# A change to a kernel

A Trainium2 kernel in raw Bass. Each change is traced through the code before it is run; then its result is given, and at the end why.

## The inputs

From the reference program:

~~~python
kernel_name = 'mk_xattn_ffn_d2_seqx_r4_e7d21c'
~~~

The reference program's inputs, by name, type and shape:

~~~text
x: float32 [4, 1024, 256]
ctx_1024: float32 [4, 154, 256]
mask_Bx1x1xS2_ik0: int32 [4, 1, 1, 154]
L0_xattn_W: float32 [256, 512]
L0_xattn_b: float32 [256]
L0_ffn_Wg: float32 [8, 256]
L0_ffn_W1: float32 [8, 512, 256]
L0_ffn_W2: float32 [8, 256, 512]
L0_ffn_W3: float32 [8, 512, 256]
L1_xattn_W_out: float32 [256, 256]
L1_ffn_w_gate: float32 [768, 256]
L1_ffn_w_up: float32 [768, 256]
L1_ffn_w_down: float32 [256, 768]
~~~

## The kernel

This version passes the check below. Parts that the changes do not touch are left out, as marked.

~~~python
from contextlib import ExitStack
import numpy as np
import concourse.bass as bass
from concourse import mybir
F32 = mybir.dt.float32
F32R = mybir.dt.float32r
BF16 = mybir.dt.bfloat16
I32 = mybir.dt.int32
U32 = mybir.dt.uint32
I16 = mybir.dt.int16
U16 = mybir.dt.uint16
ALU = mybir.AluOpType
ACT = mybir.ActivationFunctionType
AX = mybir.AxisListType
P = 128
B, L, D = 4, 1024, 256
N = B * L
NT = N // P
BT = L // P
DC = D // P
S2 = 154
SR = S2 - P
E, CAP, H = 8, 512, 512
# ... lines 24 to 27 left out
HEADS, HD = 16, 16
HI = 768
HIC = HI // P
DIGITS = 15
QB = 32
EPS = 1e-5
STEP = 4
NS = NT // STEP
C_ID, C_BLK, C_TRI = 0, P, 2 * P
# ... lines 37 to 42 left out
C_ONE = C_TILE + 2 * P
# ... lines 44 to 65 left out
class Chain:
    def __init__(self, eng, sem):
        self.eng, self.sem, self.n = eng, sem, 0
    def step(self, ins):
        ins.then_inc(self.sem, 1)
        self.n += 1
    def wait(self):
        self.eng.wait_ge(self.sem, self.n)
    def link(self, ins):
        self.step(ins)
        self.wait()
# ... lines 77 to 109 left out
def norm_variance(dve, ch, stats, mean, var, tmp):
    ch.link(dve.tensor_tensor(mean, stats[:, :, 1], stats[:, :, 4], ALU.add))
    ch.step(dve.tensor_scalar(mean, mean, 0.5, None, ALU.mult))
    ch.step(dve.tensor_tensor(tmp, stats[:, :, 1], stats[:, :, 4], ALU.subtract))
    ch.link(dve.tensor_tensor(var, stats[:, :, 2], stats[:, :, 5], ALU.add))
    ch.step(dve.tensor_scalar(var, var, 1.0 / D, EPS, ALU.mult, ALU.add))
    ch.link(dve.tensor_tensor(tmp, tmp, tmp, ALU.mult))
    ch.link(dve.scalar_tensor_tensor(var, tmp, 0.25, var, ALU.mult, ALU.add))
def norm_rstd(dve, ch, root, var, rstd, tmp):
    ch.link(dve.reciprocal(rstd, root))
    ch.link(dve.tensor_tensor(tmp, rstd, rstd, ALU.mult))
    ch.link(dve.tensor_tensor(tmp, tmp, var, ALU.mult))
    ch.link(dve.tensor_scalar(tmp, tmp, -0.5, 1.5, ALU.mult, ALU.add))
    ch.link(dve.tensor_tensor(rstd, rstd, tmp, ALU.mult))
def build(nc, a, out):
    with ExitStack() as ctx:
        def sem(name):
            return ctx.enter_context(nc.semaphore(name))
        def sb(stack, name, shape, dt=F32):
            return stack.enter_context(nc.sbuf_tensor(name, shape, dt))
        bank = [ctx.enter_context(nc.psum_tensor(f"bank{i}", [P, 1024], F32)) for i in range(4)]
        x3_dram = nc.dram_tensor("x3_dram", (N, D), F32, kind="Internal").ap()
        x2_dram = nc.dram_tensor("x2_dram", (N, D), F32, kind="Internal").ap()
        row_dram = nc.dram_tensor("row_dram", (N, ROW), F32, kind="Internal").ap()
        def tiles(dram):
            return dram.rearrange("(t p) d -> p t d", p=P)
# ... lines 136 to 145 left out
        ident = cst[:, C_ID:C_ID + P]
        ones = cst[:, C_ONE:C_ONE + P]
        x1 = sb(ctx, "x1", [P, NT, D])
        stats = sb(ctx, "stats", [P, NT, 6])
        mean = sb(ctx, "mean", [P, NT])
        rstd = sb(ctx, "rstd", [P, NT])
        var = sb(ctx, "var", [P, NT])
        root = sb(ctx, "root", [P, NT])
        tmp = sb(ctx, "tmp", [P, NT])
        idx = sb(ctx, "idx", [P, E, CT], U32)
        wupT = sb(ctx, "wupT", [P, DC, HI])
        wgateT = sb(ctx, "wgateT", [P, DC, HI])
        wdownT = sb(ctx, "wdownT", [P, HIC, D])
# ... lines 159 to 163 left out
        xr = sb(resid, "xr", [P, NT, D])
# ... lines 165 to 171 left out
        with ExitStack() as st:
            wx2T = sb(st, "wx2T", [P, DC, D])
            b_bc = sb(st, "b_bc", [P, D])
            ctx_lo = sb(st, "ctx_lo", [P, B, D])
            ctx_hi = sb(st, "ctx_hi", [SR, B, D])
# ... lines 177 to 183 left out
                def _(sp):
                    sp.dma_start(cst[:], a["cst"]).then_inc(cst_in, 16)
                    for b in range(B):
                        sp.dma_start(xr[:, b * BT:(b + 1) * BT, :],
                                     tiles(a["x"])[:, b * BT:(b + 1) * BT, :]).then_inc(x_in[b], 16)
                @block.scalar
                def _(act):
                    act.dma_start(ctx_lo[:], a["ctx"][:, 0:P, :].rearrange("b s d -> s b d")).then_inc(ctx_in, 16)
                    act.dma_start(ctx_hi[:], a["ctx"][:, P:S2, :].rearrange("b s d -> s b d")).then_inc(ctx_in, 16)
                    act.dma_start(wx2T[:], a["wx2T"].rearrange("(c p) e -> p c e", p=P)).then_inc(wx_in, 16)
                    act.dma_start(b_bc[:], a["b"].rearrange("(o d) -> o d", o=1).broadcast_to([P, D])).then_inc(wx_in, 16)
                    act.dma_start(wx1T[:], a["wx1T"].rearrange("(c p) e -> p c e", p=P)).then_inc(wx_in, 16)
                    act.dma_start(wgT[:], a["wgT"].rearrange("(c p) e -> p c e", p=P)).then_inc(wx_in, 16)
                    act.wait_ge(x_stat, NT + 1)
                    act.activation(root[:], var[:], ACT.Sqrt).then_inc(x_root, 1)
                    act.wait_ge(wx_in, 64)
# ... lines 200 to 241 left out
        with nc.Block() as block:
# ... lines 243 to 266 left out
            def _(pe):
                pe.sem_inc(b_t, 2)
                def turned(s, i):
                    pe.wait_ge(b_xn, s * STEP + STEP)
                    pe.wait_ge(b_xnT, s + 1)
                    for k in range(STEP):
                        for c in range(DC):
                            mm = pe.transpose(bank[i][:, (k * DC + c) * P:(k * DC + c + 1) * P],
                                              xn[i][:, k, c * P:(c + 1) * P], ident)
                    mm.then_inc(b_t, 1)
# ... lines 277 to 286 left out
            def _(act):
                act.sem_inc(b_xnT, 2)
                def copied(s, i):
                    act.wait_ge(b_t, s + 3)
                    act.copy(xnT[i][:].rearrange("p k c t -> p (k c t)"), bank[i][:, :]).then_inc(b_xnT, 1)
                act.preload_act_table(ACT.Sqrt)
                paired(act, NS, copied)
                act.wait_ge(b_var, 1)
                act.activation(root[:], var[:], ACT.Sqrt).then_inc(b_root, 1)
            @block.gpsimd
            def _(pool):
                for s in range(NS):
                    t = slice(s * STEP, (s + 1) * STEP)
                    b = s * STEP // BT
                    pool.tensor_tensor(x1[:, t, :], xr[:, t, :], bias[:, b:b + 1, :].broadcast_to([P, STEP, D]),
                                       ALU.add).then_inc(b_pre, 1)
        c_xn, c_t, c_xnT, c_mm, c_sc = (sem(n) for n in ("c_xn", "c_t", "c_xnT", "c_mm", "c_sc"))
        c_row = [sem(f"c_row{i}") for i in range(2)]
        with nc.Block() as block:
# ... lines 306 to 320 left out
            def _(sp):
                for i in range(2):
                    sp.sem_inc(c_row[i], 16)
                def written(s, i):
                    sp.wait_ge(c_xn, s * STEP + STEP)
                    sp.dma_start(tiles(row_dram)[:, bass.ds(s * STEP, STEP), 0:D], xn[i][:]).then_inc(c_row[i], 16)
                paired(sp, NS, written)
                for i in range(2):
                    sp.wait_ge(c_row[i], 16 + 16 * (NS // 2))
            @block.tensor
            def _(pe):
                pe.sem_inc(c_t, 2)
                def turned(s, i):
                    pe.wait_ge(c_xn, s * STEP + STEP)
                    pe.wait_ge(c_xnT, s + 1)
                    for k in range(STEP):
                        for c in range(DC):
                            mm = pe.transpose(bank[i][:, (k * DC + c) * P:(k * DC + c + 1) * P],
                                              xn[i][:, k, c * P:(c + 1) * P], ident)
                    mm.then_inc(c_t, 1)
# ... lines 341 to 350 left out
            def _(act):
                act.sem_inc(c_xnT, 2)
                def copied(s, i):
                    act.wait_ge(c_t, s + 3)
                    act.copy(xnT[i][:].rearrange("p k c t -> p (k c t)"), bank[i][:, :]).then_inc(c_xnT, 1)
                act.preload_act_table(ACT.Exp)
                paired(act, NS, copied)
        with ExitStack() as st:
# ... lines 359 to 379 left out
            wT = sb(st, "wT", [P, NT, E])
            idx32 = sb(st, "idx32", [32, E, 16], U32)
            sgn, cnt0, want, cnt, rowmax, negmax, star, need, sume, rsum = (small[:, i:i + 1] for i in range(10))
            d_dve, d_cnt, d_pe, d_act, d_bits, d_out = (sem(n) for n in ("d_dve", "d_cnt", "d_pe", "d_act", "d_bits", "d_out"))
            d_tot, d_wt, d_idx, d_x1 = sem("d_tot"), sem("d_wt"), sem("d_idx"), sem("d_x1")
# ... lines 385 to 387 left out
            with nc.Block() as block:
                @block.sync
                def _(sp):
                    sp.dma_start(digits[:], a["digits"]).then_inc(d_bits, 16)
                    for b in range(B):
                        t = slice(b * BT, (b + 1) * BT)
                        sp.dma_start(tiles(x2_dram)[:, t, :], x1[:, t, :]).then_inc(d_x1, 16)
                    sp.wait_ge(d_wt, 1)
                    sp.dma_start(tiles(row_dram)[:, :, D:ROW], wT[:]).then_inc(d_out, 16)
# ... lines 397 to 400 left out
                    sp.wait_ge(d_x1, 16 * B)
                @block.vector
                def _(dve):
# ... lines 404 to 473 left out
                    dve.engine_nop().then_inc(d_cnt, 1)
# ... lines 475 to 484 left out
                def _(act):
                    act.wait_ge(d_dve, 12)
                    act.activation(v[:], sg[:], ACT.Exp, bias=negmax).then_inc(d_act, 1)
                @block.tensor
                def _(pe):
# ... lines 490 to 503 left out
                    pe.transpose(bank[2][0:1, 0:P], rowmax, ident).then_inc(d_pe, 1)
                    pe.wait_ge(d_cnt, CB + 3)
                    pe.matmul(bank[2][:, 512:512 + E], ones[0:1, :], emax[:], start=True, stop=True).then_inc(d_pe, 1)
# ... lines 507 to 517 left out
                            for j in range(SEG):
                                n = (k * E + e) * SEG + j
                                mm = pe.matmul(bank[3][0:32, 512 + e * 32:512 + (e + 1) * 32], hot_hi[:, n, :],
                                               hot_lo[:, n, :, :].rearrange("p n l -> p (n l)"),
                                               start=(k + j == 0), stop=(k == 1 and j == SEG - 1))
# ... lines 523 to 531 stand in the diff
            wmax = sb(st, "wmax", [P, NW // QB])
            winv = sb(st, "winv", [P, NW // QB])
            w1 = [sb(st, f"w1_{i}", [P, DC, H]) for i in range(2)]
            w3 = [sb(st, f"w3_{i}", [P, DC, H]) for i in range(2)]
            w2 = [sb(st, f"w2_{i}", [P, HC, D]) for i in range(2)]
# ... lines 537 to 542 left out
            e_idx, e_xT, e_xc, e_h, e_gate, e_hT, e_y, e_yw, e_put = (
                sem(n) for n in ("e_idx", "e_xT", "e_xc", "e_h", "e_gate", "e_hT", "e_y", "e_yw", "e_put"))
            e_free = sem("e_free")
            e_go = sem("e_go")
            e_got = [sem(f"e_got{i}") for i in range(2)]
            e_w = [sem(f"e_w{i}") for i in range(2)]
            with nc.Block() as block:
                @block.sync
                def _(sp):
                    def weights(e, i):
                        sp.wait_ge(e_y, e + 1)
                        sp.dma_start(w1[i][:], a["w1T"][bass.ds(e, 1)].rearrange("o (c p) h -> p (o c) h", p=P)).then_inc(e_w[i], 16)
                        sp.dma_start(w3[i][:], a["w3T"][bass.ds(e, 1)].rearrange("o (c p) h -> p (o c) h", p=P)).then_inc(e_w[i], 16)
                        sp.dma_start(w2[i][:], a["w2T"][bass.ds(e, 1)].rearrange("o (c p) d -> p (o c) d", p=P)).then_inc(e_w[i], 16)
                    paired(sp, E, weights)
# ... lines 558 to 610 left out
                def _(act):
                    act.sem_inc(e_xc, 1)
                    def copied(e, i):
                        act.wait_ge(e_xT, e + 3)
                        act.copy(xgT[i][:].rearrange("p c t -> p (c t)"), bank[0][:, :]).then_inc(e_xc, 1)
# ... lines 616 to 623 left out
                    at = 0
# ... lines 625 to 632 left out
                def _(pe):
                    pe.sem_inc(e_xT, 2)
                    pe.sem_inc(e_y, 2)
                    def turned(e, i):
                        pe.wait_ge(e_got[i], e * (8 * CT) + (16 * CT - 8 * CT * i))
                        pe.wait_ge(e_xc, e + 1)
                        for c in range(DC):
                            for k in range(CT):
                                mm = pe.transpose(bank[0][:, c * CAP + k * P:c * CAP + (k + 1) * P],
                                                  xg[i][:, k, c * P:(c + 1) * P], ident)
                        mm.then_inc(e_xT, 1)
                    def ffn(e, i, more):
# ... lines 645 to 653 left out
                        if more:
                            turned(e + 1, 1 - i)
# ... lines 656 to 658 left out
                            for c in range(HC):
                                mm = pe.matmul(bank[3][:, k * D:(k + 1) * D], hT[:, c, k * P:(k + 1) * P], w2[i][:, c, :],
                                               start=(c == 0), stop=(c == HC - 1))
                        mm.then_inc(e_y, 1)
# ... lines 663 to 716 stand in the diff
            G, GH = 4, 4
            RR = GH * SR
            SW = 64
            PR = HEADS // 2
# ... lines 721 to 727 stand in the diff
            sc_lo, sc_rr = sb(st, "sc_lo", [P, B]), sb(st, "sc_rr", [RR, B])
            bi_lo, bi_rr, bi_hi = sb(st, "bi_lo", [P, B]), sb(st, "bi_rr", [RR, B]), sb(st, "bi_hi", [SR, B])
            anyv = sb(st, "anyv", [P, B])
            kx = [sb(st, f"kx{n}", [n, HEADS, SW], F32R) for n in (P, SR)]
            kxb = [sb(st, f"kxb{n}", [n, HEADS, MW], BF16) for n in (P, SR)]
            K = [sb(st, f"K{i}", [P, PR, 2, P], F32R) for i in range(2)]
            Kr = [sb(st, f"Kr{i}", [P, PR, RR], F32R) for i in range(2)]
            Kb = [sb(st, f"Kb{i}", [P, G, GH, S2], BF16) for i in range(2)]
            V = [sb(st, f"V{i}", [P, PR, 2, 2 * HD]) for i in range(2)]
            Vr = [sb(st, f"Vr{i}", [RR, G, GH, HD]) for i in range(2)]
# ... lines 738 to 757 stand in the diff
            units = G * (GH + 1)
            NKX, NKE = 12, 12
# ... lines 760 to 808 stand in the diff
                    for b in range(2):
                        bb = i * 2 + b
                        for r in range(2):
                            s = bb * 2 + r
# ... lines 813 to 815 left out
            with nc.Block() as block:
                @block.sync
                def _(sp):
                    def tails(b, i, at):
                        sp.wait_ge(g_done, b + 1)
                        for h in range(GH):
                            sp.dma_start(Vr[i][h * SR:(h + 1) * SR, :, h, :],
                                         a["ctx"][bass.ds(at, 1), P:S2, :].rearrange("o s (g h d) -> (o s) g h d", g=G, h=GH)[:, :, h, :]
                                         ).then_inc(g_vr[i], 16)
                    blocks(sp, lambda: tails(0, 0, 0), tails, lambda s, b, r, nx: None)
                    sp.wait_ge(g_vr[0], 16 * GH * 3)
                    sp.wait_ge(g_vr[1], 16 * GH * 2)
                @block.gpsimd
                def _(pool):
                    def keys(b, i, at):
                        pool.wait_ge(g_kt, b + 1)
                        pool.wait_ge(g_done, b + 1)
                        pool.sem_inc(g_go, 1)
                        for n, (c, bi) in enumerate(((ctx_lo, bi_lo), (ctx_hi, bi_hi))):
                            k = c[:, bass.ds(at, 1), :].rearrange("p o (h d) -> p (o h) d", d=HD)
                            pool.tensor_copy(kx[n][:, :, 0:HD], k).then_inc(g_kx, 1)
                            pool.tensor_copy(kx[n][:, :, HD:2 * HD], k).then_inc(g_kx, 1)
                            pool.tensor_copy(kxb[n][:, :, 0:HD], k).then_inc(g_kx, 1)
                            pool.tensor_copy(kxb[n][:, :, HD:HD + 1], bi[:, bass.ds(at, 1)].unsqueeze(1).broadcast_to([bi.shape[0], HEADS, 1])).then_inc(g_kx, 1)
                            pool.wait_ge(g_kx, b * NKX + n * 5 + 1)
                            pool.sem_inc(g_go, 1)
                            pool.tensor_tensor(kx[n][:, :, 2 * HD:3 * HD], k, kx[n][:, :, 0:HD].bitcast(F32), ALU.subtract).then_inc(g_kx, 1)
                        for h in range(2):
                            pool.tensor_copy(V[i][:, :, h, h * HD:(h + 1) * HD],
                                             ctx_lo[:, bass.ds(at, 1), :].rearrange("p o (n h d) -> p (o n) h d", h=2, d=HD)[:, :, h, :]).then_inc(g_kx, 1)
# ... lines 846 to 856 stand in the diff
                    def body(s, b, r, nx):
                        pool.wait_ge(g_tf, s * QT + QT)
                        split(s + 1)
                    blocks(pool, first, keys, body)
                @block.vector
                def _(dve):
                    def keys(b, i, at):
                        for n, col in enumerate((sc_lo, bi_lo, sc_rr, bi_rr)):
                            rows = P if n < 2 else RR
                            dve.wait_ge(g_done, b + 1)
                            dve.tensor_copy(mcol[i][0:rows, n:n + 1], col[:, bass.ds(at, 1)]).then_inc(g_mc, 1)
                        dve.wait_ge(g_kt, b + 2)
                        for t, src in enumerate((TB, MX)):
                            src = src[:].rearrange("p (n s) -> p n s", n=4)
                            for h in range(2):
                                rows = slice(h * SW, (h + 1) * SW)
                                dve.tensor_copy(K[i][rows, 4 * t:4 * t + 4, h, :], src[rows, :, 0:P]).then_inc(g_K, 1)
                                for o in range(2):
                                    at_ = (o * 2 + h) * SR
                                    dve.tensor_copy(Kr[i][rows, :, :].rearrange("p (t n o) r -> p t n o r", t=2, o=2)[:, t, :, o, at_:at_ + SR],
                                                    src[rows, :, :].rearrange("p (n o) s -> p n o s", o=2)[:, :, o, P:S2]).then_inc(g_K, 1)
# ... lines 878 to 884 stand in the diff
                                                  mean[:, bass.ds(t, 1)], rstd[:, bass.ds(t, 1)], ALU.subtract, ALU.mult).then_inc(done, 1)
                    def maximum(n, m):
                        dve.wait_ge(g_mx, n * 16 + m + 1)
                        k, g = m // G, m % G
# ... lines 889 to 897 stand in the diff
                        dve.reciprocal(d, d).then_inc(g_n, 1)
                        dve.wait_ge(g_n, s * 16 + h * 8 + k * 2 + 2)
                        dve.tensor_tensor(attT[h][:, k * P:(k + 1) * P], o, d, ALU.mult).then_inc(g_n, 1)
                    def first():
                        dve.sem_inc(g_red, 2)
# ... lines 903 to 916 stand in the diff
                        queries(n, nx)
                        for m in range(16):
                            maximum(n, m)
                            if m >= 8 and m % 2 == 0:
# ... lines 921 to 927 stand in the diff
                        dve.wait_ge(g_x3, s + 2)
                        for k in range(QT):
                            dve.bn_stats(stats[:, s * QT + k, :], xr[:, s * QT + k, :]).then_inc(g_st, 1)
                    blocks(dve, first, keys, body)
                @block.scalar
                def _(act):
                    act.preload_act_table(ACT.Exp)
                    def cast(n):
                        act.wait_ge(g_tb, n + 1)
                        act.copy(qTb[:].rearrange("p k g t -> p (k g t)"), TB[:].bitcast(BF16)).then_inc(g_qTb, 1)
                    def keys(b, i, at):
                        act.wait_ge(g_kt, b + 2)
                        act.wait_ge(g_done, b + 1)
                        for h in range(GH):
                            rows = slice(h * MW, (h + 1) * MW)
                            act.copy(Kb[i][rows, :, h, :], SP_[rows, 0:G * S2 // 2].bitcast(BF16).rearrange("p (g s) -> p g s", g=G)).then_inc(g_Kb, 1)
# ... lines 944 to 952 stand in the diff
                        act.sem_inc(g_p, 2)
                        act.sem_inc(g_ob, 1)
                        keys(0, 0, 0)
                        cast(0)
                        turned(0)
                    def body(s, b, r, nx):
                        if r == 0:
                            act.wait_ge(g_mc, s * 2 + 4)
                        for n in range(units):
                            h = n % (GH + 1)
                            act.wait_ge(g_s, s * units + n + 1)
                            act.wait_ge(g_pv, s * units + n + 1)
                            rows, at = (P, 0) if h < GH else (RR, 2)
                            act.activation(pr[n % 2][0:rows, :], SP_[0:rows, (n % 2) * half:(n % 2 + 1) * half], ACT.Exp,
                                           bias=mcol[b][0:rows, at + 1:at + 2], scale=mcol[b][0:rows, at:at + 1]).then_inc(g_p, 1)
# ... lines 968 to 975 left out
                def _(pe):
                    def keys(b, i, at):
                        pe.wait_ge(g_kx, b * NKX + NKX)
                        for n in range(PR):
                            dst = (TB, MX)[n // 4][:].bitcast(F32R)[:, (n % 4) * 256:(n % 4) * 256 + S2]
# ... lines 981 to 983 left out
                        for g in range(G):
                            dst = SP_[:, g * S2 // 2:(g + 1) * S2 // 2].bitcast(BF16)
                            four = [t[:, g * GH:(g + 1) * GH, :].rearrange("p h w -> p (h w)") for t in kxb]
                            pe.transpose(dst[:, 0:P], four[0], identb[:])
                            mm = pe.transpose(dst[:, P:S2], four[1], identb[0:SR, 0:SR])
                        mm.then_inc(g_kt, 1)
                    def turn_bf16(n):
                        pe.wait_ge(g_qb, n * QT + QT)
                        for k in range(QT):
                            for g in range(G):
                                mm = pe.transpose(TB[:].bitcast(BF16)[:, (k * G + g) * P:(k * G + g + 1) * P],
                                                  qb[:, k, g * GH:(g + 1) * GH, :].rearrange("p h w -> p (h w)"), identb[:])
                        mm.then_inc(g_tb, 1)
                    def maximum(n, i, m):
                        k, g = m // G, m % G
                        if m == 0:
                            pe.wait_ge(g_qTb, n + 1)
                        pe.wait_ge(g_red, n * 16 + m + 1)
                        for u in range(2):
                            mm = pe.matmul((MX, TB)[m % 2][:, u * half:u * half + 2 * S2], qTb[:, k, g, :],
                                           Kb[i][:, g, u * 2:u * 2 + 2, :].rearrange("p h s -> p (h s)"), start=True, stop=True)
                        mm.then_inc(g_mx, 1)
                    def turn(n):
                        pe.wait_ge(g_qx, n * 3 + 4)
# ... lines 1008 to 1014 stand in the diff
                            mm.then_inc(g_tf, 1)
                    def first():
                        pe.sem_inc(g_kt, 1)
                        pe.sem_inc(g_done, 2)
                        pe.sem_inc(g_pv, 2)
# ... lines 1020 to 1026 left out
                    def body(s, b, r, nx):
                        def score(n):
                            g, h = n // (GH + 1), n % (GH + 1)
                            pe.wait_ge(g_p, s * units + n + 1)
                            dst = SP_[:, (n % 2) * half:(n % 2 + 1) * half]
                            if h < GH:
                                at = g * GH + ORDER[h]
                                mm = pe.matmul(dst, K[b][:, at // 2, at % 2, :], qT[:, at // 2, :, :].rearrange("p k t -> p (k t)"),
                                               start=True, stop=True)
                            else:
                                for o in range(2):
                                    mm = pe.matmul(dst[0:RR, :], Kr[b][:, 2 * g + o, :], qT[:, 2 * g + o, :, :].rearrange("p k t -> p (k t)"),
                                                   start=(o == 0), stop=(o == 1))
                            mm.then_inc(g_s, 1)
                        def values(n):
                            g, h = n // (GH + 1), n % (GH + 1)
                            pe.wait_ge(g_p, s * units + n + 3)
                            if n == 0:
                                pe.wait_ge(g_x3, s + 1)
                            if n % (units // 2) == 0:
                                pe.wait_ge(g_ob, s * 2 + n // (units // 2) + 1)
                            if h < GH:
                                at = g * GH + ORDER[h]
                                rows = slice(at % 8 // 2 * 32, at % 8 // 2 * 32 + 32)
                                for o, w in enumerate((V[b][:, at // 2, at % 2, :], ones2[:, at % 2, :])):
                                    mm = pe.matmul(OO[rows, o * half:(o + 1) * half], w, pr[n % 2][:, :], start=(at % 2 == 0), stop=False,
                                                   skip_group_check=True)
                            else:
                                rows = slice(g % 2 * 64, g % 2 * 64 + 64)
                                for o, w in enumerate((Vr[b][:, g, :, :].rearrange("r h d -> r (h d)"), tailones[:])):
# ... lines 1057 to 1064 stand in the diff
                            pe.wait_ge(g_Kb, s * 2 + 6)
                        score(0)
                        for n in range(units):
                            if n == TURN_AT:
                                if r == 1:
# ... lines 1070 to 1077 left out
                        for k in range(QT):
                            pe.wait_ge(g_n, s * 16 + k * 2 + 11)
                            for c in range(DC):
                                mm = pe.matmul(OO[:, k * D:(k + 1) * D], attT[c][:, k * P:(k + 1) * P], woT[:, c, :],
                                               start=(c == 0), stop=(c == DC - 1))
                        mm.then_inc(g_pj, 1)
# ... lines 1084 to 1091 stand in the diff
        MAGIC = 1.5 * 2.0 ** 23
        xqT = x1[:].rearrange("p t d -> p (t d)").rearrange("p (c t) -> p c t", c=DC)
        with ExitStack() as st:
            xn = sb(st, "hxn", [P, NT, D])
            xq = [sb(st, f"xq{i}", [P, STEP, D]) for i in range(2)]
            h_x3, h_dve, h_var, h_root, h_xn, h_am, h_pe, h_xq, h_t, h_xqT = (
                sem("h_" + n) for n in "x3 dve var root xn am pe xq t xqT".split())
            with nc.Block() as block:
                @block.sync
                def _(sp):
                    for b in range(B):
                        t = slice(b * BT, (b + 1) * BT)
                        sp.dma_start(tiles(x3_dram)[:, t, :], xr[:, t, :]).then_inc(h_x3, 16)
                    sp.wait_ge(h_x3, 16 * B)
                @block.vector
                def _(dve):
                    ch = Chain(dve, h_dve)
                    norm_variance(dve, ch, stats, mean[:], var[:], tmp[:])
                    dve.engine_nop().then_inc(h_var, 1)
                    dve.wait_ge(h_root, 1)
                    norm_rstd(dve, ch, root[:], var[:], rstd[:], tmp[:])
                    def largest(s, i):
                        for k in range(STEP):
                            t = s * STEP + k
                            dve.tensor_scalar(xn[:, t, :], xr[:, t, :], mean[:, bass.ds(t, 1)], rstd[:, bass.ds(t, 1)],
                                              ALU.subtract, ALU.mult).then_inc(h_xn, 1)
# ... lines 1118 to 1131 left out
                def _(act):
                    act.preload_act_table(ACT.Sqrt)
                    act.wait_ge(h_var, 1)
                    act.activation(root[:], var[:], ACT.Sqrt).then_inc(h_root, 1)
                    act.sem_inc(h_xqT, 2)
                    def rounded(s, i):
                        act.wait_ge(h_t, s + 3)
                        act.activation(xqT[:, :, bass.ds(s * STEP * P, STEP * P)], bank[i][:].rearrange("p (c t) -> p c t", c=DC),
                                       ACT.Copy, bias=-MAGIC).then_inc(h_xqT, 1)
                    paired(act, NS, rounded)
                @block.tensor
                def _(pe):
                    spread_max(pe, h_dve, h_pe, 13)
                    pe.sem_inc(h_t, 2)
                    def turned(s, i):
                        pe.wait_ge(h_xq, s + 1)
                        pe.wait_ge(h_xqT, s + 1)
                        for k in range(STEP):
                            for c in range(DC):
                                mm = pe.transpose(bank[i][:, (c * STEP + k) * P:(c * STEP + k + 1) * P],
                                                  xq[i][:, k, c * P:(c + 1) * P], ident)
                        mm.then_inc(h_t, 1)
                    paired(pe, NS, turned)
# ... lines 1155 to 1163 left out
        u_mm, u_f, u_am, u_dve, u_pe, u_q = (sem("u_" + n) for n in "mm f am dve pe q".split())
        with nc.Block() as block:
# ... lines 1166 to 1197 left out
            def _(dve):
# ... lines 1199 to 1203 left out
                def scaled(base, turned, at):
                    dve.wait_ge(u_am, base + NC)
                    global_max(dve, ch, NC, u_pe, turned)
                    dve.wait_ge(u_pe, turned + 2)
# ... lines 1208 to 1221 left out
        with ExitStack() as st:
# ... lines 1223 to 1228 left out
            k_gq, k_sg, k_sq, k_g, k_am, k_dve, k_pe, k_go = (sem("k_" + n) for n in "gq sg sq g am dve pe go".split())
# ... lines 1230 to 1306 left out
                def _(pe):
                    spread_max(pe, k_dve, k_pe, 1)
                    spread_max(pe, k_dve, k_pe, 1 + 1 + 5 + 1)
        upst.close()
        with ExitStack() as st:
            OW = HIC * TB_
            xtmp = x1[:].rearrange("p t d -> p (t d)")
            oi = [xtmp[:, i * OW // 2:(i + 1) * OW // 2].bitcast(I16).rearrange("p (c t) -> p c t", c=HIC) for i in range(2)]
            x3, y = ([xtmp[:, OW + (2 * n + i) * STEP * D:OW + (2 * n + i + 1) * STEP * D].rearrange("p (k d) -> p k d", k=STEP)
# ... lines 1316 to 1355 left out
                def _(act):
                    def integers(s, i):
                        act.wait_ge(m_l, s + 1)
                        act.sem_inc(m_go, 1)
                        act.activation(oi[i], fb[:, :, bass.ds(s * TB_, TB_)], ACT.Copy, scale=qs[:, 9:10]).then_inc(m_i, 1)
                        act.wait_ge(m_i, s + 1)
                        act.wait_ge(m_mm, s + 1)
                        act.copy(oh[i][:], oi[i]).then_inc(m_h, 1)
                    paired(act, NB_, integers)
# ... lines 1365 to 1383 left out
def kernel(x, ctx_1024, mask_Bx1x1xS2_ik0, L0_xattn_W, L0_xattn_b, L0_ffn_Wg, L0_ffn_W1, L0_ffn_W2, L0_ffn_W3,
# ... lines 1385 to 1387 left out
    def turned(w):
        return np.ascontiguousarray(np.swapaxes(np.asarray(w), -1, -2))
# ... lines 1390 to 1409 left out
~~~

## The check

Each version is built for the chip and then run in the instruction-level simulator with its race detector on. The run must end, and the outputs must be finite and agree with the reference within bounds. A version can fail by a data race, a semaphore race, a deadlock, NaN or inf, wrong values, a read of memory that it has not written, or a refusal by the build. The simulator fills memory that was never written with NaN and refuses most reads of bytes that still belong to an earlier tile. The race detector takes semaphore waits and drains, with what follows from them, as order. Queue order serves between TensorE's matmuls and transposes, except in the row-tile case below; on another engine it does not order a compute instruction's write after an earlier compute instruction's read, whatever the distance. It also counts as data races, when nothing orders them, two engines on one PSUM bank and 32-partition quadrant, reads included; two matmuls from different row tiles of one tiling mode into one bank and quadrant; and two Pool instructions in which different Q7 cores both read or both write the same 16 partitions, the cores being counted from each operand's start partition. A wait on an engine's compute instruction covers its earlier compute instructions. Most reads of SBUF or PSUM bytes last written under another tensor's name are refused, padding included.

## Change 1, to the kernel above

~~~diff
--- before.py
+++ after.py
@@ -523,9 +523,8 @@
                     mm.then_inc(d_pe, 1)
         l0.close()
         NW = 2 * HIC * D + DC * HI
-        quant = ctx.enter_context(ExitStack())
-        wn = sb(quant, "wn", [P, NW])
-        wblk = wn[:].rearrange("p (n q) -> p n q", q=QB)
+        wn = x1[:].rearrange("p t d -> p (t d)")[:, 0:NW]
+        wblk = wn.rearrange("p (n q) -> p n q", q=QB)
         f_w, f_dve = sem("f_w"), sem("f_dve")
         with ExitStack() as st:
             wi = sb(st, "wi", [P, NW], I16)
@@ -663,54 +662,6 @@
                     turned(0, 0)
                     chained(pe, E, ffn)
         with ExitStack() as st:
-            f_in = [sem(f"f_in{b}") for b in range(B)]
-            f_norm, f_st, f_root, f_var, f_cp, f_wt = (sem(n) for n in ("f_norm", "f_st", "f_root", "f_var", "f_cp", "f_wt"))
-            with nc.Block() as block:
-                @block.sync
-                def _(sp):
-                    for b in range(B):
-                        t = slice(b * BT, (b + 1) * BT)
-                        sp.dma_start(xr[:, t, :], tiles(x2_dram)[:, t, :]).then_inc(f_in[b], 16)
-                @block.scalar
-                def _(act):
-                    for i, wT in enumerate((wupT, wgateT)):
-                        for c in range(DC):
-                            act.wait_ge(f_wt, i * DC + c + 1)
-                            act.copy(wT[:, c, :], bank[i * DC + c][:, 0:HI]).then_inc(f_cp, 1)
-                    for g in range(2):
-                        act.wait_ge(f_wt, 2 * DC + g + 1)
-                        act.copy(wdownT[:, g * 3:g * 3 + 3, :], bank[g][:, 0:3 * D].rearrange("p (c d) -> p c d", c=3)).then_inc(f_cp, 1)
-                    act.wait_ge(f_var, 1)
-                    act.activation(root[:], var[:], ACT.Sqrt).then_inc(f_root, 1)
-                @block.vector
-                def _(dve):
-                    ch = Chain(dve, f_norm)
-                    for b in range(B):
-                        dve.wait_ge(f_in[b], 16)
-                        for t in range(b * BT, (b + 1) * BT):
-                            dve.bn_stats(stats[:, t, :], xr[:, t, :]).then_inc(f_st, 1)
-                    dve.wait_ge(f_st, NT)
-                    norm_variance(dve, ch, stats, mean[:], var[:], tmp[:])
-                    dve.engine_nop().then_inc(f_var, 1)
-                    dve.wait_ge(f_root, 1)
-                    norm_rstd(dve, ch, root[:], var[:], rstd[:], tmp[:])
-                @block.tensor
-                def _(pe):
-                    for i in range(2):
-                        for c in range(DC):
-                            for n in range(HIC):
-                                w = wn[:, i * HIC * D + n * D + c * P:i * HIC * D + n * D + (c + 1) * P]
-                                mm = pe.transpose(bank[i * DC + c][:, n * P:(n + 1) * P], w, ident)
-                            mm.then_inc(f_wt, 1)
-                    pe.wait_ge(f_cp, 2 * DC)
-                    for g in range(2):
-                        for c in range(3):
-                            for n in range(DC):
-                                at = 2 * HIC * D + n * HI + (g * 3 + c) * P
-                                mm = pe.transpose(bank[g][:, c * D + n * P:c * D + (n + 1) * P], wn[:, at:at + P], ident)
-                        mm.then_inc(f_wt, 1)
-        quant.close()
-        with ExitStack() as st:
             QT = 4
             QN = QT * P
             NQ = N // QN
@@ -721,7 +672,14 @@
             MROW = 3 * HD
             MW = 32
             woT = sb(st, "woT", [P, DC, D])
-            ctx_lo = sb(st, "actx_lo", [P, B, D])
+            free = x1[:].rearrange("p t d -> p (t d)")
+            def place(at, n):
+                return free[:, at * QN:(at + n) * QN]
+            pr = [place(i, 1) for i in range(2)]
+            ob = [place(2 + 2 * i, 2) for i in range(2)]
+            attT = [place(6 + i, 1) for i in range(2)]
+            q = place(8, 2).rearrange("p (t h d) -> p t h d", t=QT, h=HEADS)
+            ctx_lo = place(10, 2).rearrange("p (b d) -> p b d", b=B)
             ctx_hi = sb(st, "actx_hi", [SR, B, D])
             mk_lo, mk_rr, mk_hi = sb(st, "mk_lo", [P, B], I32), sb(st, "mk_rr", [RR, B], I32), sb(st, "mk_hi", [SR, B], I32)
             va_lo, va_rr, va_hi = sb(st, "va_lo", [P, B]), sb(st, "va_rr", [RR, B]), sb(st, "va_hi", [SR, B])
@@ -738,20 +696,16 @@
             mcol = [sb(st, f"mcol{i}", [P, 4]) for i in range(2)]
             ones2 = sb(st, "ones2", [P, 2, 2 * HD])
             tailones = sb(st, "tailones", [RR, GH * HD])
-            q = sb(st, "q", [P, QT, HEADS, HD])
             qb = sb(st, "qb", [P, QT, HEADS, MW], BF16)
             qx = sb(st, "qx", [P, QT, HEADS, SW], F32R)
             qTb = sb(st, "qTb", [P, QT, G, P], BF16)
             qT = sb(st, "qT", [P, PR, QT, P], F32R)
-            pr = [sb(st, f"pr{i}", [P, QN]) for i in range(2)]
-            ob = [sb(st, f"ob{i}", [P, 2 * QN]) for i in range(2)]
-            attT = [sb(st, f"attT{i}", [P, QN]) for i in range(2)]
             identb = sb(st, "identb", [P, P], BF16)
             identr = sb(st, "identr", [P, P], F32R)
             g_in, g_dve, g_mk, g_any, g_pool, g_set = (sem(n) for n in ("g_in", "g_dve", "g_mk", "g_any", "g_pool", "g_set"))
-            (g_q, g_qb, g_qx, g_tb, g_qTb, g_mx, g_red, g_tf, g_qTa, g_qTd, g_s, g_p, g_pv, g_n, g_pj, g_x3, g_kx, g_kt,
+            (g_q, g_qb, g_qx, g_tb, g_qTb, g_mx, g_red, g_tf, g_qTa, g_s, g_p, g_pv, g_n, g_pj, g_x3, g_kx, g_kt,
              g_K, g_Kb, g_mc, g_done, g_go, g_ob, g_st) = (sem("g_" + n) for n in (
-                "q qb qx tb qTb mx red tf qTa qTd s p pv n pj x3 kx kt K Kb mc done go ob st".split()))
+                "q qb qx tb qTb mx red tf qTa s p pv n pj x3 kx kt K Kb mc done go ob st".split()))
             g_vr = [sem(f"g_vr{i}") for i in range(2)]
             TB, MX, SP_, OO = bank
             half = 512
@@ -760,49 +714,88 @@
             ORDER = (0, 2, 1, 3)
             TURN_AT = 2
             MAX_AT = 4
+            f_in = [sem(f"f_in{b}") for b in range(B)]
+            f_norm, f_st, f_root, f_var, f_cp, f_wt = (sem(n) for n in ("f_norm", "f_st", "f_root", "f_var", "f_cp", "f_wt"))
             with nc.Block() as block:
                 @block.sync
                 def _(sp):
-                    sp.dma_start(ctx_lo[:], a["ctx"][:, 0:P, :].rearrange("b s d -> s b d")).then_inc(g_in, 16)
-                    sp.dma_start(ctx_hi[:], a["ctx"][:, P:S2, :].rearrange("b s d -> s b d")).then_inc(g_in, 16)
-                    sp.dma_start(woT[:], a["woT"].rearrange("(c p) e -> p c e", p=P)).then_inc(g_in, 16)
-                    sp.dma_start(tailones[:], a["tail"]).then_inc(g_in, 16)
-                    sp.dma_start(mk_lo[:], a["maskT"][0:P, :]).then_inc(g_mk, 16)
-                    sp.dma_start(mk_hi[:], a["maskT"][P:S2, :]).then_inc(g_mk, 16)
+                    for b in range(B):
+                        t = slice(b * BT, (b + 1) * BT)
+                        sp.dma_start(xr[:, t, :], tiles(x2_dram)[:, t, :]).then_inc(f_in[b], 16)
+                @block.scalar
+                def _(act):
+                    act.dma_start(ctx_lo, a["ctx"][:, 0:P, :].rearrange("b s d -> s b d")).then_inc(g_in, 16)
+                    act.dma_start(ctx_hi[:], a["ctx"][:, P:S2, :].rearrange("b s d -> s b d")).then_inc(g_in, 16)
+                    act.dma_start(woT[:], a["woT"].rearrange("(c p) e -> p c e", p=P)).then_inc(g_in, 16)
+                    act.dma_start(tailones[:], a["tail"]).then_inc(g_in, 16)
+                    act.dma_start(mk_lo[:], a["maskT"][0:P, :]).then_inc(g_mk, 16)
+                    act.dma_start(mk_hi[:], a["maskT"][P:S2, :]).then_inc(g_mk, 16)
                     for h in range(GH):
-                        sp.dma_start(mk_rr[h * SR:(h + 1) * SR, :], a["maskT"][P:S2, :]).then_inc(g_mk, 16)
-                    sp.wait_ge(g_in, 64)
+                        act.dma_start(mk_rr[h * SR:(h + 1) * SR, :], a["maskT"][P:S2, :]).then_inc(g_mk, 16)
+                    for i, wT in enumerate((wupT, wgateT)):
+                        for c in range(DC):
+                            act.wait_ge(f_wt, i * DC + c + 1)
+                            act.copy(wT[:, c, :], bank[i * DC + c][:, 0:HI]).then_inc(f_cp, 1)
+                    for g in range(2):
+                        act.wait_ge(f_wt, 2 * DC + g + 1)
+                        act.copy(wdownT[:, g * 3:g * 3 + 3, :], bank[g][:, 0:3 * D].rearrange("p (c d) -> p c d", c=3)).then_inc(f_cp, 1)
+                    act.wait_ge(f_var, 1)
+                    act.activation(root[:], var[:], ACT.Sqrt).then_inc(f_root, 1)
+                    act.wait_ge(g_in, 64)
+                @block.vector
+                def _(dve):
+                    ch_a = Chain(dve, g_dve)
+                    dve.wait_ge(g_mk, 16 * 6)
+                    for m, va in ((mk_lo, va_lo), (mk_hi, va_hi), (mk_rr, va_rr)):
+                        ch_a.step(dve.tensor_scalar(va[:], m[:], 0.0, None, ALU.not_equal))
+                    ch_a.step(dve.tensor_copy(identb[:], ident))
+                    ch_a.step(dve.tensor_copy(identr[:], ident))
+                    ch = Chain(dve, f_norm)
+                    for b in range(B):
+                        dve.wait_ge(f_in[b], 16)
+                        for t in range(b * BT, (b + 1) * BT):
+                            dve.bn_stats(stats[:, t, :], xr[:, t, :]).then_inc(f_st, 1)
+                    dve.wait_ge(f_st, NT)
+                    norm_variance(dve, ch, stats, mean[:], var[:], tmp[:])
+                    dve.engine_nop().then_inc(f_var, 1)
+                    dve.wait_ge(f_root, 1)
+                    norm_rstd(dve, ch, root[:], var[:], rstd[:], tmp[:])
+                    dve.wait_ge(g_any, 1)
+                    ch_a.link(dve.tensor_scalar(anyv[:], TB[:, 1000:1000 + B], 0.0, None, ALU.is_gt))
+                    for va, bi, n in ((va_lo, bi_lo, P), (va_hi, bi_hi, SR), (va_rr, bi_rr, RR)):
+                        ch_a.link(dve.tensor_tensor(bi[:], va[:], anyv[0:n, :], ALU.subtract))
+                        ch_a.link(dve.tensor_scalar(bi[:], bi[:], 1e20, None, ALU.mult))
+                    for va, s_ in ((va_lo, sc_lo), (va_rr, sc_rr)):
+                        ch_a.link(dve.tensor_scalar(s_[:], va[:], 1.0 / 16, None, ALU.mult))
+                    dve.wait_ge(g_pool, 17)
+                    for t in kx:
+                        ch_a.step(dve.tensor_copy(t[:, :, MROW:MROW + 1], ones[0:t.shape[0], 0:HEADS].unsqueeze(2)))
+                    ch_a.step(dve.memset(qb[:, :, :, HD:HD + 1], 1.0))
+                    for h in range(2):
+                        ch_a.step(dve.memset(ones2[:, h, h * HD:(h + 1) * HD], 1.0))
+                    ch_a.wait()
+                @block.tensor
+                def _(pe):
+                    for i in range(2):
+                        for c in range(DC):
+                            for n in range(HIC):
+                                w = wn[:, i * HIC * D + n * D + c * P:i * HIC * D + n * D + (c + 1) * P]
+                                mm = pe.transpose(bank[i * DC + c][:, n * P:(n + 1) * P], w, ident)
+                            mm.then_inc(f_wt, 1)
+                    pe.wait_ge(f_cp, 2 * DC)
+                    for g in range(2):
+                        for c in range(3):
+                            for n in range(DC):
+                                at = 2 * HIC * D + n * HI + (g * 3 + c) * P
+                                mm = pe.transpose(bank[g][:, c * D + n * P:c * D + (n + 1) * P], wn[:, at:at + P], ident)
+                        mm.then_inc(f_wt, 1)
+                    pe.wait_ge(g_dve, 3)
+                    pe.matmul(TB[:, 1000:1000 + B], ones, va_lo[:], start=True, stop=False)
+                    pe.matmul(TB[:, 1000:1000 + B], ones[0:SR, :], va_hi[:], start=False, stop=True).then_inc(g_any, 1)
                 @block.gpsimd
                 def _(pool):
                     for t in (*K, *Kr, *Kb, *V, *Vr, *kx, *kxb, qx, qb, ones2):
                         pool.memset(t[:].bitcast(F32) if t.dtype == F32R else t[:], 0.0).then_inc(g_pool, 1)
-                @block.vector
-                def _(dve):
-                    ch = Chain(dve, g_dve)
-                    dve.wait_ge(g_mk, 16 * 6)
-                    for m, va in ((mk_lo, va_lo), (mk_hi, va_hi), (mk_rr, va_rr)):
-                        ch.step(dve.tensor_scalar(va[:], m[:], 0.0, None, ALU.not_equal))
-                    ch.step(dve.tensor_copy(identb[:], ident))
-                    ch.step(dve.tensor_copy(identr[:], ident))
-                    dve.wait_ge(g_any, 1)
-                    ch.link(dve.tensor_scalar(anyv[:], TB[:, 0:B], 0.0, None, ALU.is_gt))
-                    for va, bi, n in ((va_lo, bi_lo, P), (va_hi, bi_hi, SR), (va_rr, bi_rr, RR)):
-                        ch.link(dve.tensor_tensor(bi[:], va[:], anyv[0:n, :], ALU.subtract))
-                        ch.link(dve.tensor_scalar(bi[:], bi[:], 1e20, None, ALU.mult))
-                    for va, s_ in ((va_lo, sc_lo), (va_rr, sc_rr)):
-                        ch.link(dve.tensor_scalar(s_[:], va[:], 1.0 / 16, None, ALU.mult))
-                    dve.wait_ge(g_pool, 17)
-                    for t in kx:
-                        ch.step(dve.tensor_copy(t[:, :, MROW:MROW + 1], ones[0:t.shape[0], 0:HEADS].unsqueeze(2)))
-                    ch.step(dve.memset(qb[:, :, :, HD:HD + 1], 1.0))
-                    for h in range(2):
-                        ch.step(dve.memset(ones2[:, h, h * HD:(h + 1) * HD], 1.0))
-                    ch.wait()
-                @block.tensor
-                def _(pe):
-                    pe.wait_ge(g_dve, 3)
-                    pe.matmul(TB[:, 0:B], ones, va_lo[:], start=True, stop=False)
-                    pe.matmul(TB[:, 0:B], ones[0:SR, :], va_hi[:], start=False, stop=True).then_inc(g_any, 1)
             def blocks(eng, first, key_prep, body):
                 first()
                 with eng.Fori(0, B // 2, 1) as i:
@@ -846,11 +839,11 @@
                     def split(n):
                         pool.wait_ge(g_q, n * QT + QT)
                         pool.sem_inc(g_go, 1)
-                        pool.tensor_copy(qx[:, :, :, 0:HD], q[:]).then_inc(g_qx, 1)
-                        pool.tensor_copy(qx[:, :, :, 2 * HD:3 * HD], q[:]).then_inc(g_qx, 1)
+                        pool.tensor_copy(qx[:, :, :, 0:HD], q).then_inc(g_qx, 1)
+                        pool.tensor_copy(qx[:, :, :, 2 * HD:3 * HD], q).then_inc(g_qx, 1)
                         pool.wait_ge(g_qx, n * 3 + 2)
                         pool.sem_inc(g_go, 1)
-                        pool.tensor_tensor(qx[:, :, :, HD:2 * HD], q[:], qx[:, :, :, 0:HD].bitcast(F32), ALU.subtract).then_inc(g_qx, 1)
+                        pool.tensor_tensor(qx[:, :, :, HD:2 * HD], q, qx[:, :, :, 0:HD].bitcast(F32), ALU.subtract).then_inc(g_qx, 1)
                     def first():
                         keys(0, 0, 0)
                         split(0)
@@ -878,7 +871,7 @@
                     def queries(n, at):
                         dve.wait_ge(g_tb, n)
                         dve.wait_ge(g_qx, n * 3 + 1)
-                        for dst, done in ((qb[:, :, :, 0:HD], g_qb), (q[:], g_q)):
+                        for dst, done in ((qb[:, :, :, 0:HD], g_qb), (q, g_q)):
                             for k in range(QT):
                                 t = at * QT + k
                                 dve.tensor_scalar(dst[:, k, :, :], xr[:, bass.ds(t, 1), :].rearrange("p o (h d) -> p (o h) d", d=HD),
@@ -889,9 +882,6 @@
                         dve.tensor_reduce(qx[:, k, g * GH:(g + 1) * GH, MROW].rearrange("p (u h) -> p u h", u=2),
                                           (MX, TB)[m % 2][:].rearrange("p (u x) -> p u x", u=2)[:, :, 0:2 * S2].rearrange("p u (h s) -> p u h s", h=2),
                                           AX.X, ALU.max, negate=True).then_inc(g_red, 1)
-                    def turned(n):
-                        dve.wait_ge(g_tf, n * QT + QT)
-                        dve.tensor_copy(qT[:, :, QT - 1, :], TB[:].rearrange("p (n t) -> p n t", n=PR)).then_inc(g_qTd, 1)
                     def divided(s, h, k):
                         dve.wait_ge(g_ob, s * 2 + h + 2)
                         o, d = (ob[h][:, w * QN + k * P:w * QN + (k + 1) * P] for w in range(2))
@@ -903,14 +893,13 @@
                         dve.sem_inc(g_n, 1)
                         dve.sem_inc(g_x3, 1)
                         dve.sem_inc(g_qx, 1)
-                        for dst, done in ((qb[:, :, :, 0:HD], g_qb), (q[:], g_q)):
+                        for dst, done in ((qb[:, :, :, 0:HD], g_qb), (q, g_q)):
                             for k in range(QT):
                                 dve.tensor_scalar(dst[:, k, :, :], xr[:, k, :].rearrange("p (h d) -> p h d", d=HD),
                                                   mean[:, k:k + 1], rstd[:, k:k + 1], ALU.subtract, ALU.mult).then_inc(done, 1)
                         keys(0, 0, 0)
                         for m in range(16):
                             maximum(0, m)
-                        turned(0)
                     def body(s, b, r, nx):
                         n = s + 1
                         dve.wait_ge(g_x3, s + 1)
@@ -921,7 +910,6 @@
                                 divided(s, 0, (m - 8) // 2)
                         for k in range(QT):
                             divided(s, 1, k)
-                        turned(n)
                         dve.wait_ge(g_pj, s + 1)
                         x = xr[:, bass.ds(s * QT, QT), :]
                         dve.tensor_tensor(x, x, OO[:].rearrange("p (k d) -> p k d", k=QT), ALU.add).then_inc(g_x3, 1)
@@ -944,9 +932,9 @@
                     def outputs(s, h):
                         act.wait_ge(g_pv, s * units + (h + 1) * (units // 2) + 2)
                         act.wait_ge(g_n, s * 16 + h * 8 + 1)
-                        act.copy(ob[h][:], OO[:]).then_inc(g_ob, 1)
+                        act.copy(ob[h], OO[:]).then_inc(g_ob, 1)
                     def turned(n):
-                        for f in range(QT - 1):
+                        for f in range(QT):
                             act.wait_ge(g_tf, n * QT + f + 1)
                             act.copy(qT[:, :, f, :], (MX, TB)[f % 2][:].rearrange("p (n t) -> p n t", n=PR)).then_inc(g_qTa, 1)
                     def first():
@@ -1008,7 +996,7 @@
                         pe.wait_ge(g_red, n * 16 + 18)
                         for f in range(QT):
                             if f >= 2:
-                                pe.wait_ge(g_qTa, n * 3 + f - 1)
+                                pe.wait_ge(g_qTa, n * QT + f - 1)
                             for m in range(PR):
                                 mm = pe.transpose((MX, TB)[f % 2][:].bitcast(F32R)[:, m * P:(m + 1) * P],
                                                   qx[:, f, 2 * m:2 * m + 2, :].rearrange("p h w -> p (h w)"), identr[:])
@@ -1057,8 +1045,7 @@
                                     mm = pe.matmul(OO[rows, o * half:(o + 1) * half], w, pr[n % 2][0:RR, :], start=False, stop=True,
                                                    skip_group_check=True)
                             mm.then_inc(g_pv, 1)
-                        pe.wait_ge(g_qTa, s * 3 + 3)
-                        pe.wait_ge(g_qTd, s + 1)
+                        pe.wait_ge(g_qTa, s * QT + QT)
                         if r == 0:
                             pe.wait_ge(g_vr[b], s * 16 - 32 * b + 64)
                         if r == 1:
@@ -1084,8 +1071,7 @@
                         if r == 1:
                             pe.sem_inc(g_done, 1)
                     def next_keys(b, i, at):
-                        pe.wait_ge(g_qTa, b * 6)
-                        pe.wait_ge(g_qTd, b * 2)
+                        pe.wait_ge(g_qTa, b * 2 * QT)
                         keys(b, i, at)
                     blocks(pe, first, next_keys, body)
         QMAX = 32767.0
~~~

### Trace

1. The hunks, in order.
 - `wn` stops being its own tensor and becomes columns 0:NW of `x1`; `wblk` follows.
 - The weight-transpose and norm block is removed, with its `f_*` semaphores and `quant.close()`.
 - `pr`, `ob`, `attT`, `q`, `ctx_lo` become slices of `x1` through `place`.
 - Their old tensors and `g_qTd` go.
 - The removed block is merged with the attention set-up block. The mask and context DMAs move to the scalar queue, and the "any" matmul moves from `TB[:, 0:B]` to `TB[:, 1000:1004]`.
 - `q[:]` and `ob[h][:]` become `q` and `ob[h]`.
 - The DVE `turned` goes; ACT `turned` copies all four tiles. PE waits change from 3 to QT per tile, and in `next_keys` from `b * 6` to `b * 2 * QT`.

2. Layout in `x1`. The row is NT*D = 32*256 = 8192 columns. NW = 2*6*256 + 2*768 = 4608. With QN = 512 the places are:
 - `pr`: 0:1024
 - `ob`: 1024:3072
 - `attT`: 3072:4096
 - `q`: 4096:5120
 - `ctx_lo`: 5120:6144
 
 All are in bounds. Does the `ctx_lo` DMA, in flight while PE reads `wn`, touch it? 5120 is above 4608, so no. `pr`, `ob`, `attT` and `q` overlap `wn`, but their first writes are in the following Block, after PE has read `wn` in this one. The DMA storing `x1` to `x2_dram` is closed earlier by `sp.wait_ge(d_x1, 16 * B)`. The lines that fill `wn` are left out; they come after that block. Every tenant's bytes are now under the name `x1`. Space shrinks.

3. Does the removed DVE `turned` leave a gap? ACT now copies f = 0..3 and adds four to `g_qTa` per tile.
 - For n = 0, f = 2, PE waits for 1, which is the copy of MX at f = 0. For f = 3 it waits for 2, which is TB at f = 1.
 - For n = 5, f = 3 the wait is 22, the second copy of that tile (20 + 2).
 - The body at s = 0 waits for 4, and at s = 7 for 32. Both are the full count, so TB and MX are drained before later maxima overwrite them.
 - `next_keys` needs two tiles per block, `b * 8`. The old figure was 6 from ACT plus 2 from DVE, so the counts agree.

4. Which orders were carried by DVE's removed wait on `g_tf`? DVE rewrites the `MROW` column of `qx` in `maximum(n, m)`, and PE reads `qx` in `turn(n-1)`. DVE waits `g_mx` >= n*16+m+1, which PE signals after that earlier turn, and a wait on an engine's compute instruction covers its earlier compute instructions. Pool's rewrite of `qx` still has `pool.wait_ge(g_tf, s * QT + QT)`. ACT's write of `qT[:, :, 3, :]` follows `g_tf` >= n*4+4, signalled after the previous tile's score matmuls on PE. These close.

5. Merged block, DVE and DMA side. `g_mk` receives 2 + 4 = 6 DMAs, 96, matching `16 * 6`. `ch_a` uses `g_dve` and `ch` uses `f_norm`, so the chains do not mix. `g_pool` counts K 2, Kr 2, Kb 2, V 2, Vr 2, kx 2, kxb 2, qx, qb, ones2 = 17, matching the wait. ACT waits `g_in` >= 64 for four DMAs. No cycle appears: PE's `g_dve` >= 3 needs only the masks, and DVE's `g_any` wait comes after `f_root`, which depends on ACT work that PE feeds earlier.

6. PSUM in the merged block. `bank[0]` is `TB`, 1024 fp32 columns, hence two 2 KiB PSUM banks: columns 0:512 and 512:1024. The Trainium skill's PSUM page gives 512 fp32 per bank. It says two engines on one bank and quadrant collide whatever the address, a TensorE write against a ScalarE read included. Column 1000 was evidently chosen to avoid the transposed data at 0:768, but it lies in the second bank, together with 512:768.

7. Who else touches that second bank, and when?
 - For the first pass, ACT reads `bank[0][:, 0:HI]`, i.e. 0:768, for i = 0, c = 0. PE's `pe.wait_ge(f_cp, 2 * DC)` is 4, so those four copies are done.
 - For g = 0, PE transposes into `bank[0][:, 0:768]` (c*256 + n*128, last 640:768) and raises `f_wt` to 5. ACT then runs `act.copy(wdownT[:, 0:3, :], bank[0][:, 0:3 * D]...)`, reading 0:768 on all 128 partitions, and raises `f_cp` to 5.
 - For g = 1, PE writes `bank[1]` and raises `f_wt` to 6. It then executes `pe.wait_ge(g_dve, 3)` and `pe.matmul(TB[:, 1000:1000 + B], ones, va_lo[:], start=True, stop=False)`.

8. Is the g = 0 copy ordered before that matmul? PE's last wait on `f_cp` is 4; the copy gives the fifth increment, and nothing on PE waits for it. `g_dve` >= 3 is met by DVE's first three `tensor_scalar` steps on masks, which wait only on `g_mk`, a DMA semaphore whose transfers are issued before any copy. So neither wait implies the copy. In the other direction, ACT waits for `f_wt` >= 5, which precedes the matmul on PE and does not cover it. The ACT read of 512:768 and the PE write of 1000:1004 share a bank and all four quadrants, with no order. Previously a block boundary stood between them; the merge removed it.

9. Is it also close in time? Between `f_wt` = 5 and the matmul PE has only six 128-column transposes, while ACT reads 768 elements per partition at one element per cycle. So an overlap is likely as well as unordered.

10. Remaining access: DVE reads `TB[:, 1000:1004]` after `g_any` and after `f_root`. ACT increments `f_root` after all its copies, so DVE against ACT closes. The start flag clears bits only; the transposed data in that bank stays, so values would survive.

11. Weighing. The aliases in `x1` and the recounted `g_qTa` hold. The unordered pair in step 8 exists on every schedule and is met before the attention loop. The forecast is a PSUM bank conflict, reported as a data race.

Verdict before the run: it fails with a data race (chance of passing: 4 in 100).

### Result

The version failed with a data race.

~~~text
PsumBankConflict: PSUM bank conflict (core 0): PE WRITE(bank0) and the earlier Activation READ(bank0) both use PSUM bank 1, partitions 0-31, and nothing orders them: the earlier instruction is Activation instruction #83 and engine PE is only synchronized with Activation instructions through #82.
Prior Instruction I-2293 : ACT TensorCopy wait:S[f_wt]>=5 out=[dt.float32@wdownT_set:[[1536, 128], [1, 768]]] in=[dt.float32@bank0_set:[[1024, 128], [1, 768]]]  update:S[f_cp]++1
Current Instruction I-2433 :  PE Matmult wait:S[g_dve]>=3 out=[dt.float32@bank0_set+1000:[[1024, 128], [1, 4]]] in=[dt.float32@va_lo_set:[[4, 128], [1, 4]], dt.float32@cst_set+728:[[856, 128], [1, 128]]] start_tensor_calc=True stop_tensor_calc=False tile_size=(128, 128) tile_position=(0, 0) 
  F
~~~

## Trying a fix

Step 8 found this: Activation #83 is the g = 0 copy, the fifth on f_cp, while PE is synchronized only through #82, the fourth. The matmul at bank0+1000 meets its read in PSUM bank 1. PE needs a wait for the copies before that matmul.

~~~diff
--- before.py
+++ after.py
@@ -790,4 +790,5 @@
                                 mm = pe.transpose(bank[g][:, c * D + n * P:c * D + (n + 1) * P], wn[:, at:at + P], ident)
                         mm.then_inc(f_wt, 1)
+                    pe.wait_ge(f_cp, 2 * DC + 2)
                     pe.wait_ge(g_dve, 3)
                     pe.matmul(TB[:, 1000:1000 + B], ones, va_lo[:], start=True, stop=False)
~~~

ACT raises f_cp six times in this block, so a wait for 2 * DC + 2 puts both matmuls after every copy and leaves no increment uncounted. Both last copies need only f_wt 5 and 6, which PE raises before the wait, so no cycle forms. DVE's read stays behind g_any. The risk is a fault hidden until now in the attention loop, in the x1 slices or the moved fourth qT copy, whose surrounding lines are partly left out. Chance of passing: 84 in 100.

The patched version passed the check.

The run confirms that the added wait closes the reported pair, and the check found no further fault; the patched version was not run on a chip. It cures the fault but adds more order than needed: the g = 0 copy is the fifth on `f_cp`, so `2 * DC + 1` would cover it. Waiting for the sixth gives up the matmuls' overlap with the g = 1 copy too, which reads `bank[1]`. The change is otherwise kept.

## Why change 1 failed

The deciding rule is in the check and in the Trainium skill's PSUM page: two engines on one bank and quadrant collide even at disjoint columns. Before the change a block boundary stood between copy and matmul. That page reports an error status and mostly wrong data for colliding reads, so on a chip, if the accesses overlap, the run would end with that error and the copy could read wrong data (not run).

The trace in hindsight. Step 8 decided it; the overlap in time argued in step 9 was not measured.

Step 10 is false in "so values would survive": the flag does leave the data in the bank, but by the PSUM page a ScalarE read that collides can get wrong data, so the values that reach `wdownT` are not safe.

Step 4 rested on left-out lines: where `turn` and `maximum` are called on PE, and where ACT calls `turned` in its body, is not printed. Step 2's `wn` fill is also unprinted. The patched version keeps the `x1` aliases and the `g_qTa` counts, so the check accepts both.

To carry over. When two blocks are merged, list every engine's last access to each 2 KiB PSUM bank of a multi-bank tensor and find the wait that covers it. Disjoint columns of one bank do not separate two engines on the same quadrant, and a semaphore wait that stops short of the last copy from that bank does not cover that copy.
